# Per-tile score, softmax and normalise pipeline over two PSUM banks, row-0 LayerNorm evacuation moved to the Vector engine, and PE warm-up matmuls

A Trainium2 kernel in raw Bass, reviewed for correctness before it was run.

## The reference

~~~python
import numpy as np
import jax
import jax.numpy as jnp
def _softmax(x, axis=-1):
    return jax.nn.softmax(x, axis=axis)
def _gelu(x):
    return jax.nn.gelu(x, approximate=True)
def _silu(x):
    return jax.nn.silu(x)
def _sigmoid(x):
    return jax.nn.sigmoid(x)
def _layernorm(x, axis=-1, eps=1e-05):
    m = jnp.mean(x, axis=axis, keepdims=True)
    v = jnp.var(x, axis=axis, keepdims=True)
    return (x - m) / jnp.sqrt(v + eps)
def _scatter_add(tgt, idx, src, axis=0):
    return tgt.at[idx].add(src)
def _segment_sum(src, seg, n):
    return jax.ops.segment_sum(src, seg, n)
kernel_name = 'mk_flamingo_gated_d1_seqx_r4_5b3756'
def setup_inputs(seed: int=0):
    np.random.seed(seed)
    _w = jnp.asarray
    def _rec_inputs():
        import jax
        import jax.numpy as jnp
        _rk = jax.random.key(seed)
        x = 0.0001212 + 1 * jax.random.normal(jax.random.fold_in(_rk, 1), (8, 256, 1024), jnp.float32)
        _lenS = 256 - jax.random.randint(jax.random.fold_in(_rk, 7), (8,), 0, max(1, 256 // 4) + 1, jnp.int32)
        _lenS2 = 256 - jax.random.randint(jax.random.fold_in(_rk, 8), (8,), 0, max(1, 256 // 4) + 1, jnp.int32)
        _ctx_4096P = jax.random.normal(jax.random.fold_in(_rk, 11), (8, 16, 1024), jnp.float32)
        _ctx_4096c = jax.random.dirichlet(jax.random.fold_in(_rk, 511), 0.3 * jnp.ones((16,), jnp.float32), (8, 256))
        _ctx_4096t = jnp.einsum('bsk,bkd->bsd', _ctx_4096c, _ctx_4096P)
        _ctx_4096t = _ctx_4096t * jax.lax.rsqrt(jnp.mean(jnp.square(_ctx_4096t)) + 1e-12) * 0.953939
        ctx_4096 = -0.000125008 + 0.999885 * (_ctx_4096t + 0.3 * jax.random.normal(jax.random.fold_in(_rk, 611), (8, 256, 1024), jnp.float32))
        _g = jax.random.normal(jax.random.fold_in(_rk, 9001), (2, 1), jnp.float32)
        _g = jnp.sign(_g) * jnp.maximum(jnp.abs(_g), 1.0) + (_g == 0) * 1.0
        g_xattn = _g[0]
        g_ffn = _g[1]
        return (x, ctx_4096, g_xattn, g_ffn)
    x, ctx_4096, g_xattn, g_ffn = _rec_inputs()
    def _L0_xattn_setup():
        import jax, jax.numpy as jnp
        import numpy as np
        N, C, S = (16, 128, 1024)
        rng = jax.random.key(seed)
        k1, k2, k3 = jax.random.split(rng, 3)
        return {'key': jax.random.normal(k1, (N, C, S), dtype=jnp.float32), 'value': jax.random.normal(k2, (N, C, S), dtype=jnp.float32), 'query': jax.random.normal(k3, (N, C, S), dtype=jnp.float32)}
    _L0_xattn_all = _L0_xattn_setup()
    _L0_xattn_in = {k: v for k, v in _L0_xattn_all.items() if k in ()}
    del _L0_xattn_all
    def _L0_ffn_setup():
        import jax, jax.numpy as jnp
        import numpy as np
        _FP8_MAX = 448.0
        def _quantize_fp8(w):
            scale = jnp.maximum(jnp.max(jnp.abs(w)).astype(jnp.float32) / _FP8_MAX, 1e-12)
            w_q = (w / scale).astype(jnp.float8_e4m3fn).astype(jnp.float32)
            return (w_q, scale)
        def _fake_quant_fp8_linear(x, w_q, in_scale, w_scale):
            x_q = jnp.clip(x / in_scale, -_FP8_MAX, _FP8_MAX)
            x_dq = x_q.astype(jnp.float8_e4m3fn).astype(jnp.float32) * in_scale
            w_dq = w_q * w_scale
            return jnp.einsum('bsh,ih->bsi', x_dq, w_dq)
        key = jax.random.key(seed)
        k_x, k_g, k_u, k_d = jax.random.split(key, 4)
        B, S, H, I = (4, 512, 1024, 2752)
        x = jax.random.normal(k_x, (B, S, H), dtype=jnp.float32)
        gate = jax.random.normal(k_g, (I, H), dtype=jnp.float32) * 0.05
        up = jax.random.normal(k_u, (I, H), dtype=jnp.float32) * 0.05
        down = jax.random.normal(k_d, (H, I), dtype=jnp.float32) * 0.05
        gate_w, gate_w_scale = _quantize_fp8(gate)
        up_w, up_w_scale = _quantize_fp8(up)
        down_w, down_w_scale = _quantize_fp8(down)
        one = jnp.float32(1.0)
        return {'x': x, 'gate_w': gate_w, 'up_w': up_w, 'down_w': down_w, 'gate_w_scale': gate_w_scale, 'up_w_scale': up_w_scale, 'down_w_scale': down_w_scale, 'gate_in_scale': one, 'up_in_scale': one, 'down_in_scale': one}
    _L0_ffn_all = _L0_ffn_setup()
    _L0_ffn_in = {k: v for k, v in _L0_ffn_all.items() if k in ('gate_w', 'up_w', 'down_w', 'gate_w_scale', 'up_w_scale', 'down_w_scale', 'gate_in_scale', 'up_in_scale', 'down_in_scale')}
    del _L0_ffn_all
    return {'x': x, 'ctx_4096': ctx_4096, 'g_xattn': g_xattn, 'g_ffn': g_ffn, 'L0_ffn_gate_w': _L0_ffn_in['gate_w'], 'L0_ffn_up_w': _L0_ffn_in['up_w'], 'L0_ffn_down_w': _L0_ffn_in['down_w'], 'L0_ffn_gate_w_scale': _L0_ffn_in['gate_w_scale'], 'L0_ffn_up_w_scale': _L0_ffn_in['up_w_scale'], 'L0_ffn_down_w_scale': _L0_ffn_in['down_w_scale'], 'L0_ffn_gate_in_scale': _L0_ffn_in['gate_in_scale'], 'L0_ffn_up_in_scale': _L0_ffn_in['up_in_scale'], 'L0_ffn_down_in_scale': _L0_ffn_in['down_in_scale']}
def reference(x, ctx_4096, g_xattn, g_ffn, L0_ffn_gate_w, L0_ffn_up_w, L0_ffn_down_w, L0_ffn_gate_w_scale, L0_ffn_up_w_scale, L0_ffn_down_w_scale, L0_ffn_gate_in_scale, L0_ffn_up_in_scale, L0_ffn_down_in_scale):
    import jax
    import jax.numpy as jnp
    def _L0_xattn_ref(key, value, query):
        import jax, jax.numpy as jnp
        import numpy as np
        N, C, S = (16, 128, 1024)
        KC = key.shape[1]
        sim = jnp.einsum('ncs,nds->ncd', key, query) * KC ** (-0.5)
        sim = jax.nn.softmax(sim, axis=1)
        context = jnp.einsum('ncd,nds->ncs', sim, value)
        return context
    def _L0_ffn_ref(x, gate_w, up_w, down_w, gate_w_scale, up_w_scale, down_w_scale, gate_in_scale, up_in_scale, down_in_scale):
        import jax, jax.numpy as jnp
        import numpy as np
        _FP8_MAX = 448.0
        def _quantize_fp8(w):
            scale = jnp.maximum(jnp.max(jnp.abs(w)).astype(jnp.float32) / _FP8_MAX, 1e-12)
            w_q = (w / scale).astype(jnp.float8_e4m3fn).astype(jnp.float32)
            return (w_q, scale)
        def _fake_quant_fp8_linear(x, w_q, in_scale, w_scale):
            x_q = jnp.clip(x / in_scale, -_FP8_MAX, _FP8_MAX)
            x_dq = x_q.astype(jnp.float8_e4m3fn).astype(jnp.float32) * in_scale
            w_dq = w_q * w_scale
            return jnp.einsum('bsh,ih->bsi', x_dq, w_dq)
        gate_out = _fake_quant_fp8_linear(x, gate_w, gate_in_scale, gate_w_scale)
        up_out = _fake_quant_fp8_linear(x, up_w, up_in_scale, up_w_scale)
        hidden = jax.nn.silu(gate_out) * up_out
        return _fake_quant_fp8_linear(hidden, down_w, down_in_scale, down_w_scale)
    x = x + jnp.tanh(g_xattn[0]) * _L0_xattn_ref(ctx_4096, ctx_4096, _layernorm(x, axis=-1))
    x = x + jnp.tanh(g_ffn[0]) * _L0_ffn_ref(_layernorm(x, axis=-1), L0_ffn_gate_w, L0_ffn_up_w, L0_ffn_down_w, L0_ffn_gate_w_scale, L0_ffn_up_w_scale, L0_ffn_down_w_scale, L0_ffn_gate_in_scale, L0_ffn_up_in_scale, L0_ffn_down_in_scale)
    return x
_drawn_inputs = setup_inputs
def setup_inputs(seed=0):
    import zlib
    import numpy as np
    out = dict(_drawn_inputs(seed))
    spreads = {}
    factors = {}
    for name, (base, spread) in spreads.items():
        noise = np.random.default_rng([zlib.crc32(name.encode()), seed]).standard_normal(out[name].shape)
        drawn = base * np.exp(spread * noise) if base else spread * noise
        out[name] = jnp.asarray(drawn.astype(out[name].dtype))
    for name, factor in factors.items():
        out[name] = (out[name] * factor).astype(out[name].dtype)
    return out
~~~

## The kernel before

This version passed the check below.

~~~python
from contextlib import ExitStack
import concourse.bass as bass
from concourse import mybir
P = 128
BATCH, SEQ, DIM, INNER = 8, 256, 1024, 2752
TT = SEQ // P
KD = DIM // P
HALVES = DIM // 512
PAIRS = -(-INNER // 256)
KI = 2 * PAIRS
TAIL = INNER - (PAIRS - 1) * 256
DTAIL = INNER - (KI - 1) * P
FULL = PAIRS - 1
EPS = 1e-5
FP8_MAX = 448.0
MIN_NORMAL = 2.0 ** -6
ROUND = 2.0 ** 20
SCORE_SCALE = float(SEQ) ** -0.5
def gated_xattn_ffn(nc, x, ctx, ctx_t, scalars, gate_main, gate_tail, up_main, up_tail,
                    down_main, down_tail, out):
    f32, bf16, u16 = mybir.dt.float32, mybir.dt.bfloat16, mybir.dt.uint16
    ALU, ACT, AX = mybir.AluOpType, mybir.ActivationFunctionType, mybir.AxisListType
    es = ExitStack()
    with es:
        def sb(name, shape, dt):
            return es.enter_context(nc.sbuf_tensor(name, shape, dt))
        def ps(name):
            return es.enter_context(nc.psum_tensor(name, [P, 512], f32))
        def sem(name):
            return es.enter_context(nc.semaphore(name))
        w_gate = sb("w_gate", [P, PAIRS, KD, 256], bf16)
        w_up = sb("w_up", [P, PAIRS, KD, 256], bf16)
        w_down = sb("w_down", [P, KI, DIM], bf16)
        hq = sb("hq", [P, KI, SEQ], bf16)
        qT = sb("qT", [P, 2, KD, SEQ], bf16)
        xs = [sb(f"x_row{i}", [P, TT, DIM], f32) for i in range(2)]
        ctx_sb = sb("ctx_sb", [P, TT, DIM], f32)
        ctxT = sb("ctxT", [P, KD, SEQ], f32)
        lnT = sb("lnT", [P, KD, SEQ], f32)
        probs = lnT[:, KD - TT:KD, :]
        z = lnT[:, :, :].rearrange("p (s a) n -> p s (a n)", s=2)
        qrow = sb("qrow", [P, 2, DIM], bf16)
        stage = qrow[:, :, :].rearrange("p a n -> p (a n)").bitcast(f32).rearrange("p (s n) -> p s n", s=2)
        zmag = sb("zmag", [P, 2, DIM], bf16)
        act_sb = sb("act_sb", [P, 2, 512], f32)
        hmag = sb("hmag", [P, 2, 512], bf16)
        ident = sb("ident", [P, P], f32)
        ident_b = sb("ident_b", [P, P], bf16)
        sc = sb("sc", [P, 8], f32)
        fac = sb("fac", [P, 8], f32)
        stats = sb("stats", [P, TT, HALVES, 6], f32)
        mv = sb("mv", [P, TT, 2], f32)
        veps = sb("veps", [P, TT], f32)
        rstd = sb("rstd", [P, TT], f32)
        nhalf = sb("nhalf", [P, TT], f32)
        nm = sb("nm", [P, TT], f32)
        rs2 = sb("rs2", [P, TT, 2], f32)
        nm2 = sb("nm2", [P, TT, 2], f32)
        rs2r = sb("rs2r", [P, TT, 2], f32)
        nm2r = sb("nm2r", [P, TT, 2], f32)
        mx = sb("mx", [P, TT], f32)
        nmx = sb("nmx", [P, TT], f32)
        den = sb("den", [P, TT], f32)
        rden = sb("rden", [P, TT], f32)
        ps_gate = [ps("ps_gate0"), ps("ps_gate1")]
        ps_up = [ps("ps_up0"), ps("ps_up1")]
        ps_down = [ps("ps_down0"), ps("ps_down1")]
        ps_misc = [ps("ps_misc0"), ps("ps_misc1")]
        s_scal = sem("scalars_loaded")
        s_x = [[sem(f"x_loaded{i}_{t}") for t in range(TT)] for i in range(2)]
        s_ctx = sem("ctx_loaded")
        s_ctxt = sem("ctxT_loaded")
        s_wgu = [sem(f"gate_up_weights{p}") for p in range(PAIRS)]
        s_wd = [sem(f"down_weights{h}") for h in range(2)]
        s_store = [sem(f"out_stored{t}") for t in range(TT)]
        s_pad = sem("padding_zeroed")
        s_ident = sem("identity_zeroed")
        s_const = sem("constants_ready")
        s_tanh = sem("tanh_ready")
        s_fac = sem("factors_ready")
        s_var = sem("variance_ready")
        s_rstd = sem("rstd_ready")
        s_nm1 = sem("norm1_ready")
        s_staged = sem("ln_staged")
        s_lnx = sem("ln_transposed")
        s_lne = sem("lnT_written")
        s_score = sem("scores_done")
        s_max = sem("max_ready")
        s_exp = sem("exp_done")
        s_prob = sem("probs_ready")
        s_att = sem("attended")
        s_x1 = sem("x1_ready")
        s_nm2 = sem("norm2_ready")
        s_zmag = sem("scaled_z_ready")
        s_z = sem("z_ready")
        s_q = sem("q_ready")
        s_qx = sem("q_transposed")
        s_qe = sem("qT_written")
        s_gate = sem("gate_done")
        s_up = sem("up_done")
        s_silu = sem("silu_done")
        s_h = sem("hidden_made")
        s_hq = sem("hidden_quantised")
        s_down = sem("down_done")
        s_out = sem("out_ready")
        s_dve = sem("dve_chain")
        NG = TT * HALVES
        NJ = 2 * TT
        def first(b):
            return isinstance(b, int) and b == 0
        block = es.enter_context(nc.Block())
        @block.sync
        def _(sp):
            sp.dma_start(sc[:, :], scalars.to_broadcast([P, 8])).then_inc(s_scal, 16)
            def load_x(a, t, odd):
                sp.dma_start(xs[odd][:, t, :], x[bass.ds(a, 1), t * P:(t + 1) * P, :].rearrange("o p n -> p (o n)"))\
                    .then_inc(s_x[odd][t], 16)
            def load_ctxt(a):
                sp.dma_start(ctxT[:, :, :], ctx_t[bass.ds(a, 1), :, :, :].rearrange("o p k n -> p (o k) n"))\
                    .then_inc(s_ctxt, 16)
            def load_ctx(a):
                sp.dma_start(ctx_sb[:, :, :], ctx[bass.ds(a, 1), :, :].rearrange("o (t p) n -> p (o t) n", p=P))\
                    .then_inc(s_ctx, 16)
            def store(b, t, odd):
                sp.wait_ge(s_out, NG * b + HALVES * (t + 1))
                sp.dma_start(out[bass.ds(b, 1), t * P:(t + 1) * P, :].rearrange("o p n -> p (o n)"), xs[odd][:, t, :])\
                    .then_inc(s_store[t], 16)
            def row(b, odd, following):
                if following:
                    sp.wait_ge(s_score, b + 2)
                    load_ctxt(b + 2)
                    sp.wait_ge(s_att, NG * b + 2 * NG)
                    load_ctx(b + 2)
                for t in range(TT):
                    store(b, t, odd)
                    if following:
                        sp.wait_ge(s_store[t], 16 * b + 16)
                        load_x(b + 2, t, odd)
            for t in range(TT):
                load_x(0, t, 0)
            load_ctxt(0)
            load_ctx(0)
            for t in range(TT):
                load_x(1, t, 1)
            sp.wait_ge(s_score, 1)
            load_ctxt(1)
            sp.wait_ge(s_att, NG)
            load_ctx(1)
            with sp.Fori(0, BATCH - 3, 2) as b:
                row(b, 0, True)
                row(b + 1, 1, True)
            row(BATCH - 2, 0, False)
            row(BATCH - 1, 1, False)
            for t in range(TT):
                sp.wait_ge(s_store[t], 16 * BATCH)
        @block.gpsimd
        def _(pool):
            pool.memset(w_gate[:, FULL, :, TAIL:256], 0.0).then_inc(s_pad, 1)
            pool.memset(w_up[:, FULL, :, TAIL:256], 0.0).then_inc(s_pad, 1)
            pool.wait_ge(s_pad, 2)
            pool.memset(w_down[DTAIL:P, KI - 1, :], 0.0).then_inc(s_pad, 1)
            pool.wait_ge(s_pad, 3)
            pool.memset(nhalf[:, :], -0.5).then_inc(s_const, 1)
            pool.memset(ident[:, :], 0.0).then_inc(s_ident, 1)
            pool.memset(ident_b[:, :], 0.0).then_inc(s_ident, 1)
            pool.wait_ge(s_const, 1)
            pool.wait_ge(s_ident, 2)
            for m in (ident, ident_b):
                pool.affine_select(out=m[:, :], in_=m[:, :], compare_op=ALU.not_equal, fill=1.0,
                                   base=0, pattern=[[-1, P]], channel_multiplier=1).then_inc(s_const, 1)
            def inverse_root(n, t):
                pool.wait_ge(s_var, n + 1)
                pool.tensor_tensor(rstd[:, t:t + 1], veps[:, t:t + 1], nhalf[:, t:t + 1], ALU.pow)\
                    .then_inc(s_rstd, 1)
            def load_pair(p):
                pool.dma_start(w_gate[:, p, :, :], gate_main[:, p, :, :]).then_inc(s_wgu[p], 16)
                pool.dma_start(w_up[:, p, :, :], up_main[:, p, :, :]).then_inc(s_wgu[p], 16)
            load_pair(0)
            load_pair(1)
            for t in range(TT):
                inverse_root(t, t)
            for p in range(2, FULL):
                load_pair(p)
            pool.dma_start(w_gate[:, FULL, :, 0:TAIL], gate_tail).then_inc(s_wgu[FULL], 16)
            pool.dma_start(w_up[:, FULL, :, 0:TAIL], up_tail).then_inc(s_wgu[FULL], 16)
            for t in range(TT):
                inverse_root(TT + t, t)
            half = KI // 2
            pool.dma_start(w_down[:, 0:half, :], down_main[:, 0:half, :]).then_inc(s_wd[0], 16)
            pool.dma_start(w_down[:, half:KI - 1, :], down_main[:, half:KI - 1, :]).then_inc(s_wd[1], 16)
            pool.dma_start(w_down[0:DTAIL, KI - 1, :], down_tail).then_inc(s_wd[1], 16)
            with pool.Fori(1, BATCH) as a:
                for n in range(2 * TT):
                    inverse_root(2 * TT * a + n, n % TT)
        @block.scalar
        def _(act):
            act.wait_ge(s_scal, 16)
            act.activation(fac[:, 0:2], sc[:, 0:2], ACT.Tanh).then_inc(s_tanh, 1)
            def ln_stage(a, i, odd):
                t, h = divmod(i, HALVES)
                if h == 0:
                    act.wait_ge(s_nm1, TT * a + t + 1)
                if i >= 2:
                    act.wait_ge(s_lnx, NG * a + i - 1)
                act.activation(stage[:, i % 2, :], xs[odd][:, t, h * 512:(h + 1) * 512], ACT.Identity,
                               bias=nm[:, t:t + 1], scale=rstd[:, t:t + 1]).then_inc(s_staged, 1)
            def ln_evac(a, i):
                t, h = divmod(i, HALVES)
                act.wait_ge(s_lnx, NG * a + i + 1)
                act.activation(lnT[:, 4 * h:4 * h + 4, t * P:(t + 1) * P],
                               ps_misc[i % 2][:, :].rearrange("p (k n) -> p k n", n=P), ACT.Copy)\
                    .then_inc(s_lne, 1)
            def exps(a):
                act.wait_ge(s_max, a + 1)
                for t in range(TT):
                    e = act.activation(probs[:, t, :], ps_misc[0][:, t * SEQ:(t + 1) * SEQ], ACT.Exp,
                                       bias=nmx[:, t:t + 1], scale=SCORE_SCALE, accum_out=den[:, t:t + 1])
                e.then_inc(s_exp, 1)
            def make_z(a, j, odd):
                w, t = divmod(j, TT)
                if w == 0:
                    act.wait_ge(s_nm2, TT * a + t + 1)
                if j >= 2:
                    act.wait_ge(s_q, NJ * a + j - 1)
                act.activation(zmag[:, j % 2, :], xs[odd][:, t, :], ACT.Identity,
                               bias=nm2r[:, t, w:w + 1], scale=rs2r[:, t, w:w + 1]).then_inc(s_zmag, 1)
                act.activation(z[:, j % 2, :], xs[odd][:, t, :], ACT.Identity,
                               bias=nm2[:, t, w:w + 1], scale=rs2[:, t, w:w + 1]).then_inc(s_z, 1)
            def q_evac(a, j):
                w, t = divmod(j, TT)
                act.wait_ge(s_qx, NJ * a + j + 1)
                act.activation(qT[:, w, :, t * P:(t + 1) * P],
                               ps_misc[(j + 1) % 2][:, :].bitcast(bf16).rearrange("p (k n) -> p k n", n=P), ACT.Copy)\
                    .then_inc(s_qe, 1)
            def silu(b, p):
                act.wait_ge(s_gate, PAIRS * b + p + 1)
                if p >= 2 or not first(b):
                    act.wait_ge(s_hq, PAIRS * b + p - 1)
                act.activation(act_sb[:, p % 2, :], ps_gate[p % 2][:, :], ACT.Silu,
                               scale=fac[:, 2:3]).then_inc(s_silu, 1)
            ln_stage(0, 0, 0)
            ln_stage(0, 1, 0)
            ln_evac(0, 0)
            ln_stage(0, 2, 0)
            ln_evac(0, 1)
            ln_stage(0, 3, 0)
            ln_evac(0, 2)
            ln_evac(0, 3)
            exps(0)
            make_z(0, 0, 0)
            make_z(0, 1, 0)
            make_z(0, 2, 0)
            q_evac(0, 0)
            make_z(0, 3, 0)
            q_evac(0, 1)
            act.wait_ge(s_fac, 1)
            def row(b, odd, following):
                a = b + 1
                for p in range(PAIRS):
                    if following:
                        if p == 1:
                            ln_stage(a, 0, 1 - odd)
                            ln_stage(a, 1, 1 - odd)
                        if p == 2:
                            ln_evac(a, 0)
                            ln_evac(a, 1)
                        if p == 3:
                            ln_stage(a, 2, 1 - odd)
                            ln_stage(a, 3, 1 - odd)
                        if p == 4:
                            ln_evac(a, 2)
                            ln_evac(a, 3)
                        if p == 5:
                            exps(a)
                        if p == 8:
                            make_z(a, 0, 1 - odd)
                        if p == 9:
                            make_z(a, 1, 1 - odd)
                    silu(b, p)
                    if p == 0 and first(b):
                        q_evac(b, 2)
                        q_evac(b, 3)
                if following:
                    make_z(a, 2, 1 - odd)
                    make_z(a, 3, 1 - odd)
                    q_evac(a, 0)
                    q_evac(a, 1)
                    q_evac(a, 2)
                    q_evac(a, 3)
            row(0, 0, True)
            with act.Fori(1, BATCH - 2, 2) as b:
                row(b, 1, True)
                row(b + 1, 0, True)
            row(BATCH - 1, 1, False)
        @block.tensor
        def _(pe):
            pe.wait_ge(s_const, 3)
            def ln_transposes(a, i):
                pe.wait_ge(s_staged, NG * a + i + 1)
                if i >= 2:
                    pe.wait_ge(s_lne, NG * a + i - 1)
                elif not first(a):
                    pe.wait_ge(s_qe, NJ * a)
                for k in range(4):
                    m = pe.transpose(ps_misc[i % 2][:, k * P:(k + 1) * P], stage[:, i % 2, k * P:(k + 1) * P],
                                     ident[:, :])
                m.then_inc(s_lnx, 1)
            def scores(a):
                pe.wait_ge(s_lne, NG * a + NG)
                pe.wait_ge(s_ctxt, 16 * a + 16)
                for t in range(TT):
                    for k in range(KD):
                        m = pe.matmul(ps_misc[0][:, t * SEQ:(t + 1) * SEQ], lnT[:, k, t * P:(t + 1) * P],
                                      ctxT[:, k, :], start=(k == 0), stop=(k == KD - 1))
                m.then_inc(s_score, 1)
            def attend(a, g):
                c, h = divmod(g, HALVES)
                if g == 0:
                    pe.wait_ge(s_prob, a + 1)
                    pe.wait_ge(s_ctx, 16 * a + 16)
                if g >= 2:
                    pe.wait_ge(s_x1, NG * a + g - 1)
                for t in range(TT):
                    m = pe.matmul(ps_misc[(g + 1) % 2][:, :], probs[:, t, c * P:(c + 1) * P],
                                  ctx_sb[:, t, h * 512:(h + 1) * 512], start=(t == 0), stop=(t == TT - 1))
                m.then_inc(s_att, 1)
            def q_transposes(a, j):
                pe.wait_ge(s_q, NJ * a + j + 1)
                if j >= 2:
                    pe.wait_ge(s_qe, NJ * a + j - 1)
                else:
                    pe.wait_ge(s_x1, NG * a + NG - 1 + j)
                for k in range(KD):
                    m = pe.transpose(ps_misc[(j + 1) % 2][:, :].bitcast(bf16)[:, k * P:(k + 1) * P],
                                     qrow[:, j % 2, k * P:(k + 1) * P], ident_b[:, :])
                m.then_inc(s_qx, 1)
            def product(b, p, w):
                if p == 0:
                    pe.wait_ge(s_qe, NJ * b + TT * (w + 1))
                if w == 0:
                    pe.wait_ge(s_wgu[p], 32)
                    if p >= 2 or not first(b):
                        pe.wait_ge(s_h, PAIRS * b + p - 1)
                wt, bank, done = ((w_gate, ps_gate, s_gate), (w_up, ps_up, s_up))[w]
                for i in range(2):
                    for k in range(KD):
                        m = pe.matmul(bank[p % 2][:, i * SEQ:(i + 1) * SEQ], wt[:, p, k, i * P:(i + 1) * P],
                                      qT[:, w, k, :], start=(k == 0), stop=(k == KD - 1))
                m.then_inc(done, 1)
            def down(b, g, k0, k1):
                t, h = divmod(g, HALVES)
                if k0 == 0 and (g >= 2 or not first(b)):
                    pe.wait_ge(s_out, NG * b + g - 1)
                for k in range(k0, k1):
                    if g == 0 and k % 2 == 0:
                        pe.wait_ge(s_hq, PAIRS * b + k // 2 + 1)
                    if g == 0 and k == 0:
                        pe.wait_ge(s_wd[0], 16)
                    if g == 0 and k == KI // 2:
                        pe.wait_ge(s_wd[1], 32)
                    m = pe.matmul(ps_down[g % 2][:, :], hq[:, k, t * P:(t + 1) * P],
                                  w_down[:, k, h * 512:(h + 1) * 512], start=(k == 0), stop=(k == KI - 1))
                if k1 == KI:
                    m.then_inc(s_down, 1)
            for i in range(NG):
                ln_transposes(0, i)
            scores(0)
            for g in range(NG):
                attend(0, g)
            q_transposes(0, 0)
            q_transposes(0, 1)
            pe.wait_ge(s_pad, 3)
            def row(b, following):
                a = b + 1
                for p in range(PAIRS):
                    product(b, p, 0)
                    if p == 0 and first(b):
                        q_transposes(b, 2)
                        q_transposes(b, 3)
                    if following:
                        if p == 1:
                            ln_transposes(a, 0)
                            ln_transposes(a, 1)
                        if p == 4:
                            scores(a)
                        if p == 6:
                            attend(a, 2)
                            attend(a, 3)
                    product(b, p, 1)
                    if following:
                        if p == 3:
                            ln_transposes(a, 2)
                            ln_transposes(a, 3)
                        if p == 5:
                            attend(a, 0)
                            attend(a, 1)
                down(b, 0, 0, KI - 2)
                down(b, 1, 0, KI // 2)
                down(b, 0, KI - 2, KI)
                down(b, 1, KI // 2, KI)
                if following:
                    q_transposes(a, 0)
                    q_transposes(a, 1)
                down(b, 2, 0, KI)
                if following:
                    q_transposes(a, 2)
                down(b, 3, 0, KI)
                if following:
                    q_transposes(a, 3)
            row(0, True)
            with pe.Fori(1, BATCH - 1) as b:
                row(b, True)
            row(BATCH - 1, False)
        @block.vector
        def _(dve):
            marks = [0]
            def mark(ins):
                marks[0] += 1
                ins.then_inc(s_dve, 1)
                return marks[0]
            def need(n):
                dve.wait_ge(s_dve, n)
            def fence():
                need(marks[0])
                dve.sem_clear(s_dve)
                marks[0] = 0
            dve.wait_ge(s_scal, 16)
            need(mark(dve.reciprocal(fac[:, 5:8], sc[:, 5:8])))
            dve.scalar_tensor_tensor(out=fac[:, 2:3], in0=sc[:, 2:3], scalar=-1.0, in1=sc[:, 5:6],
                                     op0=ALU.mult, op1=ALU.mult)
            need(mark(dve.scalar_tensor_tensor(out=fac[:, 3:4], in0=sc[:, 3:4], scalar=sc[:, 6:7], in1=fac[:, 7:8],
                                               op0=ALU.mult, op1=ALU.mult)))
            need(mark(dve.tensor_scalar(fac[:, 3:4], fac[:, 3:4], -1.0, None, ALU.mult)))
            dve.wait_ge(s_tanh, 1)
            dve.scalar_tensor_tensor(out=fac[:, 4:5], in0=sc[:, 4:5], scalar=sc[:, 7:8], in1=fac[:, 1:2],
                                     op0=ALU.mult, op1=ALU.mult).then_inc(s_fac, 1)
            dve.wait_ge(s_fac, 1)
            def tile_stats(t, h, odd):
                return mark(dve.bn_stats(stats[:, t, h, :], xs[odd][:, t, h * 512:(h + 1) * 512]))
            def aggregate(t):
                return mark(dve.bn_aggr(mv[:, t, :], stats[:, t, :, :].rearrange("p h s -> p (h s)")))
            def variance(t):
                dve.tensor_scalar(veps[:, t:t + 1], mv[:, t:t + 1, 1], EPS, None, ALU.add).then_inc(s_var, 1)
            def ln1_stats(a, t, odd):
                dve.wait_ge(s_x[odd][t], 8 * a + 16 - 8 * odd)
                for h in range(HALVES):
                    n = tile_stats(t, h, odd)
                need(n)
                need(aggregate(t))
                variance(t)
            def norm1(a, t):
                dve.wait_ge(s_rstd, 2 * TT * a + t + 1)
                dve.scalar_tensor_tensor(out=nm[:, t:t + 1], in0=mv[:, t:t + 1, 0], scalar=-1.0,
                                         in1=rstd[:, t:t + 1], op0=ALU.mult, op1=ALU.mult).then_inc(s_nm1, 1)
            def norm2(a, t):
                dve.wait_ge(s_rstd, 2 * TT * a + TT + t + 1)
                n = mark(dve.tensor_scalar(rs2[:, t, :], fac[:, 5:7], rstd[:, t:t + 1], None, ALU.mult))
                need(n)
                n = mark(dve.tensor_scalar(nm2[:, t, :], rs2[:, t, :], mv[:, t:t + 1, 0], -1.0, ALU.mult, ALU.mult))
                dve.tensor_scalar(rs2r[:, t, :], rs2[:, t, :], ROUND, None, ALU.mult)
                need(n)
                dve.tensor_scalar(nm2r[:, t, :], nm2[:, t, :], ROUND, None, ALU.mult).then_inc(s_nm2, 1)
            def maxima(a):
                dve.wait_ge(s_score, a + 1)
                need(mark(dve.reduce_max(mx[:, :], ps_misc[0][:, :].rearrange("p (t c) -> p t c", t=TT), AX.X)))
                dve.tensor_scalar(nmx[:, :], mx[:, :], -SCORE_SCALE, None, ALU.mult).then_inc(s_max, 1)
            def normalise(a):
                dve.wait_ge(s_exp, a + 1)
                need(mark(dve.reciprocal(rden[:, :], den[:, :])))
                for t in range(TT):
                    last = dve.tensor_scalar(probs[:, t, :], probs[:, t, :], rden[:, t:t + 1], None, ALU.mult)
                last.then_inc(s_prob, 1)
            def residual1(a, g, odd):
                c, h = divmod(g, HALVES)
                dve.wait_ge(s_att, NG * a + g + 1)
                at = xs[odd][:, c, h * 512:(h + 1) * 512]
                return dve.scalar_tensor_tensor(out=at, in0=ps_misc[(g + 1) % 2][:, :], scalar=fac[:, 0:1], in1=at,
                                                op0=ALU.mult, op1=ALU.add).then_inc(s_x1, 1)
            def attended(a, t, odd):
                for h in range(HALVES):
                    residual1(a, t * HALVES + h, odd)
                dve.wait_ge(s_x1, NG * a + HALVES * (t + 1))
                for h in range(HALVES):
                    n = tile_stats(t, h, odd)
                need(n)
                need(aggregate(t))
                variance(t)
            at = {}
            def hidden_product(b, p):
                dve.wait_ge(s_silu, PAIRS * b + p + 1)
                dve.wait_ge(s_up, PAIRS * b + p + 1)
                v = act_sb[:, p % 2, :]
                dve.scalar_tensor_tensor(out=v, in0=ps_up[p % 2][:, :], scalar=fac[:, 3:4], in1=v,
                                         op0=ALU.mult, op1=ALU.mult).then_inc(s_h, 1)
            def hidden_exponent(b, p):
                dve.wait_ge(s_h, PAIRS * b + p + 1)
                high = act_sb[:, p % 2, :].bitcast(u16).rearrange("p (n two) -> p n two", two=2)[:, :, 1]
                at["exponent"] = mark(dve.tensor_scalar(hmag[:, p % 2, :].bitcast(u16), high, 0x7F80, 0x0040,
                                                        ALU.bitwise_and, ALU.bitwise_or))
            def hidden_range(p):
                need(at["exponent"])
                m = hmag[:, p % 2, :]
                at["magnitude"] = mark(dve.tensor_scalar(m, m, 1.5 * MIN_NORMAL, 1.5 * 2.0 ** 8, ALU.max, ALU.min))
            def hidden_add(p):
                need(at["magnitude"])
                v = act_sb[:, p % 2, :]
                at["sum"] = mark(dve.scalar_tensor_tensor(out=v, in0=hmag[:, p % 2, :], scalar=ROUND, in1=v,
                                                          op0=ALU.mult, op1=ALU.add))
            def hq_pair(p):
                return hq[:, 2 * p:2 * p + 2, :].rearrange("p a n -> p (a n)")
            def hidden_subtract(b, p):
                if p == 0 and not first(b):
                    dve.wait_ge(s_down, NG * b)
                need(at["sum"])
                at["rounded"] = mark(dve.scalar_tensor_tensor(out=hq_pair(p), in0=hmag[:, p % 2, :], scalar=-ROUND,
                                                              in1=act_sb[:, p % 2, :], op0=ALU.mult, op1=ALU.add))
            def hidden_clip(p):
                need(at["rounded"])
                dve.tensor_scalar(hq_pair(p), hq_pair(p), FP8_MAX, -FP8_MAX, ALU.min, ALU.max).then_inc(s_hq, 1)
            row_at = {}
            def row_exponent(a, j):
                dve.wait_ge(s_zmag, NJ * a + j + 1)
                m = zmag[:, j % 2, :].bitcast(u16)
                row_at["exponent", j] = mark(dve.tensor_scalar(m, m, 0x7F80, 0x0040, ALU.bitwise_and, ALU.bitwise_or))
            def row_add(a, j):
                dve.wait_ge(s_z, NJ * a + j + 1)
                need(row_at["exponent", j])
                v = z[:, j % 2, :]
                row_at["sum", j] = mark(dve.scalar_tensor_tensor(
                    out=v, in0=zmag[:, j % 2, :], scalar=1.5 * MIN_NORMAL * ROUND, in1=v, op0=ALU.max, op1=ALU.add))
            def row_subtract(a, j):
                if j >= 2:
                    dve.wait_ge(s_qx, NJ * a + j - 1)
                need(row_at["sum", j])
                row_at["rounded", j] = mark(dve.scalar_tensor_tensor(
                    out=qrow[:, j % 2, :], in0=zmag[:, j % 2, :], scalar=1.5 * MIN_NORMAL * ROUND, in1=z[:, j % 2, :],
                    op0=ALU.max, op1=ALU.subtract))
            def row_clip(j):
                need(row_at["rounded", j])
                dve.tensor_scalar(qrow[:, j % 2, :], qrow[:, j % 2, :], FP8_MAX, -FP8_MAX, ALU.min, ALU.max)\
                    .then_inc(s_q, 1)
            def residual2(b, g, odd):
                t, h = divmod(g, HALVES)
                dve.wait_ge(s_down, NG * b + g + 1)
                at = xs[odd][:, t, h * 512:(h + 1) * 512]
                dve.scalar_tensor_tensor(out=at, in0=ps_down[g % 2][:, :], scalar=fac[:, 4:5], in1=at,
                                         op0=ALU.mult, op1=ALU.add).then_inc(s_out, 1)
            for t in range(TT):
                ln1_stats(0, t, 0)
            for t in range(TT):
                norm1(0, t)
            maxima(0)
            normalise(0)
            attended(0, 0, 0)
            norm2(0, 0)
            attended(0, 1, 0)
            norm2(0, 1)
            row_exponent(0, 0)
            row_add(0, 0)
            row_exponent(0, 1)
            row_subtract(0, 0)
            row_add(0, 1)
            row_clip(0)
            row_subtract(0, 1)
            row_exponent(0, 2)
            row_clip(1)
            row_add(0, 2)
            row_exponent(0, 3)
            row_subtract(0, 2)
            row_add(0, 3)
            row_clip(2)
            row_subtract(0, 3)
            row_clip(3)
            def row(b, odd, following):
                fence()
                a = b + 1
                for p in range(PAIRS):
                    if following:
                        if p == 0:
                            ln1_stats(a, 0, 1 - odd)
                            norm1(a, 0)
                        if p == 4:
                            maxima(a)
                        if p == 6:
                            for t in range(TT):
                                attended(a, t, 1 - odd)
                    hidden_product(b, p)
                    if following and p == 2:
                        norm1(a, 1)
                    if p >= 1:
                        hidden_subtract(b, p - 1)
                    hidden_exponent(b, p)
                    if p >= 1:
                        hidden_clip(p - 1)
                    hidden_range(p)
                    if following:
                        if p == 1:
                            ln1_stats(a, 1, 1 - odd)
                        if p == 6:
                            for t in range(TT):
                                norm2(a, t)
                        if p == 4:
                            normalise(a)
                        if p == 8:
                            row_exponent(a, 0)
                        if p == 9:
                            row_add(a, 0)
                        if p == 10:
                            row_exponent(a, 1)
                    hidden_add(p)
                    if following and p == 9:
                        row_subtract(a, 0)
                if following:
                    row_clip(0)
                hidden_subtract(b, PAIRS - 1)
                hidden_clip(PAIRS - 1)
                if following:
                    row_add(a, 1)
                    row_subtract(a, 1)
                    row_exponent(a, 2)
                    row_clip(1)
                residual2(b, 0, odd)
                if following:
                    row_add(a, 2)
                    row_exponent(a, 3)
                    row_subtract(a, 2)
                residual2(b, 1, odd)
                if following:
                    row_add(a, 3)
                    row_clip(2)
                    row_subtract(a, 3)
                    row_clip(3)
                residual2(b, 2, odd)
                residual2(b, 3, odd)
            row(0, 0, True)
            with dve.Fori(1, BATCH - 2, 2) as b:
                row(b, 1, True)
                row(b + 1, 0, True)
            row(BATCH - 1, 1, False)
def kernel(x, ctx_4096, g_xattn, g_ffn, L0_ffn_gate_w, L0_ffn_up_w, L0_ffn_down_w, L0_ffn_gate_w_scale,
           L0_ffn_up_w_scale, L0_ffn_down_w_scale, L0_ffn_gate_in_scale, L0_ffn_up_in_scale, L0_ffn_down_in_scale):
    import numpy as np
    import concourse.bacc as bacc
    from concourse.bass_utils import run_bass_kernel_spmd
    def up_pairs(w):
        w = np.asarray(w)
        main = w[:FULL * 256].reshape(FULL, 256, KD, P).transpose(3, 0, 2, 1)
        tail = w[FULL * 256:].reshape(TAIL, KD, P).transpose(2, 1, 0)
        return np.ascontiguousarray(main), np.ascontiguousarray(tail)
    gate_main, gate_tail = up_pairs(L0_ffn_gate_w)
    up_main, up_tail = up_pairs(L0_ffn_up_w)
    down = np.asarray(L0_ffn_down_w)
    down_main = np.ascontiguousarray(down[:, :(KI - 1) * P].reshape(DIM, KI - 1, P).transpose(2, 1, 0))
    down_tail = np.ascontiguousarray(down[:, (KI - 1) * P:].transpose(1, 0))
    ctx = np.ascontiguousarray(np.asarray(ctx_4096))
    ctx_t = np.ascontiguousarray(ctx.reshape(BATCH, SEQ, KD, P).transpose(0, 3, 2, 1))
    scalars = np.concatenate([np.asarray(s).reshape(1, 1) for s in (
        g_xattn, g_ffn, L0_ffn_gate_w_scale, L0_ffn_up_w_scale, L0_ffn_down_w_scale,
        L0_ffn_gate_in_scale, L0_ffn_up_in_scale, L0_ffn_down_in_scale)], axis=1)
    nc = bacc.Bacc("TRN2", target_bir_lowering=False, num_devices=1)
    arrays, args = {}, []
    for name, a in (("x", np.ascontiguousarray(np.asarray(x))), ("ctx", ctx), ("ctx_t", ctx_t), ("scalars", scalars),
                    ("gate_main", gate_main), ("gate_tail", gate_tail), ("up_main", up_main),
                    ("up_tail", up_tail), ("down_main", down_main), ("down_tail", down_tail)):
        arrays[name] = a
        args.append(nc.dram_tensor(name, a.shape, mybir.dt.from_np(a.dtype), kind="ExternalInput").ap())
    args.append(nc.dram_tensor("out", (BATCH, SEQ, DIM), mybir.dt.float32, kind="ExternalOutput").ap())
    gated_xattn_ffn(nc, *args)
    r = run_bass_kernel_spmd(nc, [arrays], core_ids=[0])
    return r.results[0]["out"]
~~~

## The change

The change shortens the serial prologue and the softmax stage. Each 128-query score tile gets its own PSUM bank and its own semaphore step, so that maximum and exponential of tile 0 can proceed while tile 1 is still being computed. In row 0 the Vector engine copies the transposed LayerNorm out of PSUM while ScalarE keeps staging. Dummy bf16 matmuls into `ps_down[0]` keep the PE clock from dropping during waits.

~~~diff
--- before.py
+++ after.py
@@ -15,8 +15,9 @@
 FP8_MAX = 448.0
 MIN_NORMAL = 2.0 ** -6
 ROUND = 2.0 ** 20
 SCORE_SCALE = float(SEQ) ** -0.5
+WARM = (56, 20, 150)
 def gated_xattn_ffn(nc, x, ctx, ctx_t, scalars, gate_main, gate_tail, up_main, up_tail,
                     down_main, down_tail, out):
     f32, bf16, u16 = mybir.dt.float32, mybir.dt.bfloat16, mybir.dt.uint16
     ALU, ACT, AX = mybir.AluOpType, mybir.ActivationFunctionType, mybir.AxisListType
@@ -126,9 +127,9 @@
                 sp.dma_start(out[bass.ds(b, 1), t * P:(t + 1) * P, :].rearrange("o p n -> p (o n)"), xs[odd][:, t, :])\
                     .then_inc(s_store[t], 16)
             def row(b, odd, following):
                 if following:
-                    sp.wait_ge(s_score, b + 2)
+                    sp.wait_ge(s_score, TT * b + 2 * TT)
                     load_ctxt(b + 2)
                     sp.wait_ge(s_att, NG * b + 2 * NG)
                     load_ctx(b + 2)
                 for t in range(TT):
@@ -141,9 +142,9 @@
             load_ctxt(0)
             load_ctx(0)
             for t in range(TT):
                 load_x(1, t, 1)
-            sp.wait_ge(s_score, 1)
+            sp.wait_ge(s_score, TT)
             load_ctxt(1)
             sp.wait_ge(s_att, NG)
             load_ctx(1)
             with sp.Fori(0, BATCH - 3, 2) as b:
@@ -210,13 +211,12 @@
                 act.activation(lnT[:, 4 * h:4 * h + 4, t * P:(t + 1) * P],
                                ps_misc[i % 2][:, :].rearrange("p (k n) -> p k n", n=P), ACT.Copy)\
                     .then_inc(s_lne, 1)
             def exps(a):
-                act.wait_ge(s_max, a + 1)
                 for t in range(TT):
-                    e = act.activation(probs[:, t, :], ps_misc[0][:, t * SEQ:(t + 1) * SEQ], ACT.Exp,
-                                       bias=nmx[:, t:t + 1], scale=SCORE_SCALE, accum_out=den[:, t:t + 1])
-                e.then_inc(s_exp, 1)
+                    act.wait_ge(s_max, TT * a + t + 1)
+                    act.activation(probs[:, t, :], ps_misc[t][:, 0:SEQ], ACT.Exp, bias=nmx[:, t:t + 1],
+                                   scale=SCORE_SCALE, accum_out=den[:, t:t + 1]).then_inc(s_exp, 1)
             def make_z(a, j, odd):
                 w, t = divmod(j, TT)
                 if w == 0:
                     act.wait_ge(s_nm2, TT * a + t + 1)
@@ -237,16 +237,10 @@
                 if p >= 2 or not first(b):
                     act.wait_ge(s_hq, PAIRS * b + p - 1)
                 act.activation(act_sb[:, p % 2, :], ps_gate[p % 2][:, :], ACT.Silu,
                                scale=fac[:, 2:3]).then_inc(s_silu, 1)
-            ln_stage(0, 0, 0)
-            ln_stage(0, 1, 0)
-            ln_evac(0, 0)
-            ln_stage(0, 2, 0)
-            ln_evac(0, 1)
-            ln_stage(0, 3, 0)
-            ln_evac(0, 2)
-            ln_evac(0, 3)
+            for i in range(NG):
+                ln_stage(0, i, 0)
             exps(0)
             make_z(0, 0, 0)
             make_z(0, 1, 0)
             make_z(0, 2, 0)
@@ -309,11 +303,14 @@
                 pe.wait_ge(s_lne, NG * a + NG)
                 pe.wait_ge(s_ctxt, 16 * a + 16)
                 for t in range(TT):
                     for k in range(KD):
-                        m = pe.matmul(ps_misc[0][:, t * SEQ:(t + 1) * SEQ], lnT[:, k, t * P:(t + 1) * P],
+                        m = pe.matmul(ps_misc[t][:, 0:SEQ], lnT[:, k, t * P:(t + 1) * P],
                                       ctxT[:, k, :], start=(k == 0), stop=(k == KD - 1))
-                m.then_inc(s_score, 1)
+                    m.then_inc(s_score, 1)
+            def keep_warm(n):
+                for _ in range(n):
+                    pe.matmul(ps_down[0][:, 0:P], ident_b[:, :], ident_b[:, :], start=True, stop=True)
             def attend(a, g):
                 c, h = divmod(g, HALVES)
                 if g == 0:
                     pe.wait_ge(s_prob, a + 1)
@@ -361,13 +358,16 @@
                     m = pe.matmul(ps_down[g % 2][:, :], hq[:, k, t * P:(t + 1) * P],
                                   w_down[:, k, h * 512:(h + 1) * 512], start=(k == 0), stop=(k == KI - 1))
                 if k1 == KI:
                     m.then_inc(s_down, 1)
+            keep_warm(WARM[0])
             for i in range(NG):
                 ln_transposes(0, i)
             scores(0)
+            keep_warm(WARM[1])
             for g in range(NG):
                 attend(0, g)
+            keep_warm(WARM[2])
             q_transposes(0, 0)
             q_transposes(0, 1)
             pe.wait_ge(s_pad, 3)
             def row(b, following):
@@ -459,18 +459,18 @@
                 n = mark(dve.tensor_scalar(nm2[:, t, :], rs2[:, t, :], mv[:, t:t + 1, 0], -1.0, ALU.mult, ALU.mult))
                 dve.tensor_scalar(rs2r[:, t, :], rs2[:, t, :], ROUND, None, ALU.mult)
                 need(n)
                 dve.tensor_scalar(nm2r[:, t, :], nm2[:, t, :], ROUND, None, ALU.mult).then_inc(s_nm2, 1)
-            def maxima(a):
-                dve.wait_ge(s_score, a + 1)
-                need(mark(dve.reduce_max(mx[:, :], ps_misc[0][:, :].rearrange("p (t c) -> p t c", t=TT), AX.X)))
-                dve.tensor_scalar(nmx[:, :], mx[:, :], -SCORE_SCALE, None, ALU.mult).then_inc(s_max, 1)
-            def normalise(a):
-                dve.wait_ge(s_exp, a + 1)
-                need(mark(dve.reciprocal(rden[:, :], den[:, :])))
-                for t in range(TT):
-                    last = dve.tensor_scalar(probs[:, t, :], probs[:, t, :], rden[:, t:t + 1], None, ALU.mult)
-                last.then_inc(s_prob, 1)
+            def maxima(a, t):
+                dve.wait_ge(s_score, TT * a + t + 1)
+                need(mark(dve.reduce_max(mx[:, t:t + 1], ps_misc[t][:, 0:SEQ], AX.X)))
+                dve.tensor_scalar(nmx[:, t:t + 1], mx[:, t:t + 1], -SCORE_SCALE, None, ALU.mult).then_inc(s_max, 1)
+            def normalise(a, t):
+                dve.wait_ge(s_exp, TT * a + t + 1)
+                need(mark(dve.reciprocal(rden[:, t:t + 1], den[:, t:t + 1])))
+                last = dve.tensor_scalar(probs[:, t, :], probs[:, t, :], rden[:, t:t + 1], None, ALU.mult)
+                if t == TT - 1:
+                    last.then_inc(s_prob, 1)
             def residual1(a, g, odd):
                 c, h = divmod(g, HALVES)
                 dve.wait_ge(s_att, NG * a + g + 1)
                 at = xs[odd][:, c, h * 512:(h + 1) * 512]
@@ -548,10 +548,17 @@
             for t in range(TT):
                 ln1_stats(0, t, 0)
             for t in range(TT):
                 norm1(0, t)
-            maxima(0)
-            normalise(0)
+            for i in range(NG):
+                t, h = divmod(i, HALVES)
+                dve.wait_ge(s_lnx, i + 1)
+                dve.tensor_copy(lnT[:, 4 * h:4 * h + 4, t * P:(t + 1) * P],
+                                ps_misc[i % 2][:, :].rearrange("p (k n) -> p k n", n=P)).then_inc(s_lne, 1)
+            for t in range(TT):
+                maxima(0, t)
+            for t in range(TT):
+                normalise(0, t)
             attended(0, 0, 0)
             norm2(0, 0)
             attended(0, 1, 0)
             norm2(0, 1)
@@ -579,9 +586,10 @@
                         if p == 0:
                             ln1_stats(a, 0, 1 - odd)
                             norm1(a, 0)
                         if p == 4:
-                            maxima(a)
+                            for t in range(TT):
+                                maxima(a, t)
                         if p == 6:
                             for t in range(TT):
                                 attended(a, t, 1 - odd)
                     hidden_product(b, p)
@@ -599,9 +607,10 @@
                         if p == 6:
                             for t in range(TT):
                                 norm2(a, t)
                         if p == 4:
-                            normalise(a)
+                            for t in range(TT):
+                                normalise(a, t)
                         if p == 8:
                             row_exponent(a, 0)
                         if p == 9:
                             row_add(a, 0)
~~~

## The check

The check is the build for the chip, then a run in the instruction-level simulator with its race detector on. The run must end, and the outputs must be finite and agree with the reference within bounds. The ways it can end:

A. it passes
B. a data race: two accesses to the same memory (SBUF, PSUM or DRAM) that nothing orders, a PSUM bank conflict among them
C. a semaphore race: a wait that different increments can meet, or an increment or clear that is not ordered with a wait and can change what the wait sees
D. deadlock or hang: instructions wait on each other for ever, whether the build finds the cycle, the simulator stops, or the run times out
E. NaN or inf turns up in an output or on the way
F. wrong values: finite, but they differ from the reference by more than the check allows
G. a read of memory that was never written or still holds another tile's data, or an access out of bounds
H. the build refuses the kernel: no space, an operand or instruction that the hardware rules do not allow, or a check of the builder such as low-precision accumulation
I. the chip stops the program with an error

## The review, before the run

**Score tile 1 against Exp of tile 0 (least trust).**
- `probs = lnT[:, KD - TT:KD, :]` makes `probs[:, 0, :]` the same bytes as `lnT[:, 6, 0:256]`, and `probs[:, 1, :]` the same bytes as `lnT[:, 7, 0:256]`.
- `scores` reads `lnT[:, k, t * P:(t + 1) * P]`, so tile t=1 reads `lnT[:, 6, 128:256]` at k=6. Those bytes lie inside `probs[:, 0, :]`.
- In the old code one `s_score` increment followed all sixteen matmuls, so every read of `lnT` was over before any exponential. Now `m.then_inc(s_score, 1)` sits inside the t loop.
- For row 0 the chain is: tile 0's last matmul sets `s_score` to 1; `maxima(0, 0)` waits for 1 and sets `s_max` to 1; `exps` waits for `TT * a + t + 1` = 1 and writes `lnT[:, 6, 0:256]`.
- Tile 1's increment to 2 appears nowhere in that chain. DVE waits for it only in `maxima(0, 1)`, after `s_max` is already 1. PE never waits on ACT between the two tiles.
- So the ACT write and the PE read of `lnT[:, 6, 128:256]` are unordered.
- The window is real. While PE runs k=0..5 of tile 1, DVE needs only one 256-column `reduce_max` and a one-column scale before Exp may start.
- If Exp wins, tile 1's scores take exponentials in place of normalised activations.
- The pattern recurs in every row, since `row` calls the same `scores(a)`, `maxima(a, t)` and `exps(a)`.
- Exp of tile 1 is safe: it needs `s_max` = 2a+2, hence `s_score` = 2a+2. `normalise(a, 0)` follows `maxima(a, 1)` on DVE, so it is ordered too.

**PSUM banks: safe.**
- Scores enter both `ps_misc` banks after `s_lne` reaches `NG * a + NG`, so all four evacuations are done.
- `attend` overwrites the banks after `s_prob`, which follows both exponentials.
- `maxima(a, 1)` and Exp of tile 0 may overlap, but they read different banks.

**Row-0 evacuation on DVE: safe.**
- Each copy waits `s_lnx` at i+1 and increments `s_lne`. PE waits `i - 1` before reusing a bank and 4 before scores.
- ACT's first `s_lne` increment, for row 1, depends on PE having passed the wait for 4. The two incrementing engines are therefore ordered.
- Staging waits `s_lnx` at i-1 before reusing a `stage` slot, as before.
- The shapes match: `[P, 4, 128]` fp32 on both sides.

**Counts: safe.**
- `s_score`, `s_max` and `s_exp` now step by 2 per row. SP waits `TT` for row 0 and `TT * b + 2 * TT` before reloading `ctxT`, which is the full count of row b+1.
- `s_prob` stays at one per row, through `if t == TT - 1`.
- The new `mark`/`need` pairs stay between the fences.

**Warm-up matmuls: safe.**
- They follow `pe.wait_ge(s_const, 3)`, so `ident_b` is ready.
- They write `ps_down[0]` with start and stop set. Nobody reads that bank until `down(0, 0, ...)` restarts it on the same engine.

**Deadlock: none found.** In row 0, ACT stages, PE transposes and DVE copies without a cycle. At p=4, DVE takes both maxima and then needs `silu(b, 4)`, which ACT issues before `exps(a)` at p=5. PE issues `scores(a)` between the two products of p=4.

**Numerics and uninitialised reads.** Without the overlap, the arithmetic is the old one per tile. `mx`, `nmx`, `den` and `rden` columns are each written before use. Overwritten activations would still be finite, so wrong values are the fallback if the race goes unreported.

A fix would keep `probs` out of `lnT`, or hold the first Exp until `s_score` reaches `TT * a + TT`.

Chances: A 4%, B 88%, C 1%, D 1%, E 1%, F 4%, G 0%, H 1%, I 0%.
Forecast: B.

## The result

The version failed with a data race.

~~~text
RaceCondition: Single-core race (core 0)
WRITE(lnT) without proper synchronization with prior op READ(lnT) which is PE instruction #87, but this WRITE is only synchronized with PE instructions through #80.
Prior Instruction I-729 :  PE Matmult out=[dt.float32@ps_misc1_set:[[512, 128], [1, 256]]] in=[dt.float32@ctxT_set+1536:[[2048, 128], [1, 256]], dt.float32@lnT_set+1664:[[2048, 128], [1, 128]]] start_tensor_calc=False stop_tensor_calc=False tile_size=(128, 128) tile_position=(0, 0) 
Current Instruction I-263 : ACT Activation wait:S[max_ready]>=1 out=[dt.float32@lnT_set+1536:[[2048, 128], [1, 256]], dt.float32@den_set:[[2, 128], [1, 1]]] in=[dt.float32@ps_misc0_set:[[512, 128], [1, 256]], dt.float32@nmx_set:[[2, 128], [1, 1]], 0.0625, 0] func=ActivationFunctionType.Exp  update:S[exp_done]++1
~~~

## The repair

A later version passed the same check. Against the failing version:

~~~diff
--- before.py
+++ after.py
@@ -38,10 +38,10 @@
         ctx_sb = sb("ctx_sb", [P, TT, DIM], f32)
         ctxT = sb("ctxT", [P, KD, SEQ], f32)
         lnT = sb("lnT", [P, KD, SEQ], f32)
-        probs = lnT[:, KD - TT:KD, :]
         z = lnT[:, :, :].rearrange("p (s a) n -> p s (a n)", s=2)
         qrow = sb("qrow", [P, 2, DIM], bf16)
         stage = qrow[:, :, :].rearrange("p a n -> p (a n)").bitcast(f32).rearrange("p (s n) -> p s n", s=2)
+        probs = stage[:, 1, :].rearrange("p (t c) -> p t c", t=TT)
         zmag = sb("zmag", [P, 2, DIM], bf16)
         act_sb = sb("act_sb", [P, 2, 512], f32)
         hmag = sb("hmag", [P, 2, 512], bf16)
~~~

## Which parts matter

Each of these was run through the same check:

- only the part of the repair at lines 45 to 45 (from `zmag = sb("zmag", [P, 2, DIM], bf16)`) of the failing version: passed the check

## Why

**The lines that cause it.** `probs = lnT[:, KD - TT:KD, :]` places the softmax output in blocks 6 and 7 of `lnT`. The score matmuls read that same tensor: `lnT[:, k, t * P:(t + 1) * P]`. The change moved `m.then_inc(s_score, 1)` inside the t loop. It also made `exps` wait for `TT * a + t + 1` on `s_max`, so Exp of tile 0 no longer depends on the tile 1 matmuls.

**Reading the message.**
- The read is at `lnT_set+1664`. Each `lnT` block is 256 elements, so 1664 = 6·256 + 128, which is k=6 and t=1. `ctxT_set+1536` gives k=6 again, and `ps_misc1_set` gives t=1.
- The write covers `lnT_set+1536`, 256 elements, that is 1536 to 1791. This is `probs[:, 0, :]`. Column 0 of `den` and `S[max_ready]>=1` identify it as `exps(0)` at t=0.
- The read covers 1664 to 1791, so it lies wholly inside the write.
- The PE numbers fit a count from one that leaves out waits: 56 warm-up matmuls, 16 transposes and 8 matmuls of score tile 0 make 80. Tile 1 at k=6 is the seventh after that, #87.

**Order of events.** PE instruction #80 sets `s_score` to 1. `maxima(0, 0)` on DVE sets `s_max` to 1. ACT's Exp may then write. Nothing on that path waits for `s_score` at 2, so the write is ordered after #80 but not after #87. In the earlier version a single increment followed all sixteen score matmuls, so sharing the bytes was sound.

**The repair.** The line that counts is `probs = stage[:, 1, :].rearrange("p (t c) -> p t c", t=TT)`. Run alone, that insertion passed. It rebinds the Python name after the old view was made, so Exp, normalisation and `attend` all use the new bytes. Removing the old `probs = lnT[...]` line is only tidying, because a view that nothing uses makes no access.

This is a cure. Exp no longer writes bytes that any score matmul reads, and the tile-by-tile overlap stays. The new home is the second slot of `stage`, which is also `qrow[:, 1, :]`. Existing waits order its uses:
- The last transposes that read the slot precede `s_lnx`, the evacuation, `s_lne`, the scores and hence both exponentials.
- `attend` reads `probs` before its `s_att` increments. DVE waits for all of them in `residual1` before `row_subtract` writes `qrow[:, 1, :]`.
- `ln_stage` of the next row comes after `q_evac` on ACT, which has waited `s_qx` for the last transpose of that slot.

The PSUM split, the DVE evacuation of row 0, the new counts and the warm-up matmuls stayed in the passing version. They are not faults under this check.

**Not settled.** The report names only row 0. The code gives every later row the same missing edge, but no message shows it. Whether Exp would in fact have overtaken the matmul is not shown. Making the first Exp wait for `s_score` at `TT * a + TT` should also restore the order, at the cost of the overlap between Exp of tile 0 and the matmuls of tile 1 (not run).

## On a chip

It could do harm: if ScalarE's Exp lands before the k=6 matmul of score tile 1 has read its operand, that tile contracts exponentials in place of normalised activations and the output is finite but wrong. This rests on the code and on the Trainium skill's page "Trainium Architecture — The Big Picture", which says the engines run in parallel, synchronise only through semaphores, and that unsynchronised access to the same memory is a real hazard. How often the chip would lose the race is not shown by anything here.

## The review in hindsight

The forecast and the cause were both right. The deciding step was resolving the alias to index ranges: `probs[:, 0, :]` is `lnT[:, 6, 0:256]`, and tile 1 reads `lnT[:, 6, 128:256]` at k=6. The review then followed `s_score` = 1 through `s_max` = 1 to the Exp and observed that the increment to 2 appears nowhere on that path. The tool named exactly this pair, with k=6 and `max_ready` at 1.

The review also separated the dangerous exponential from the harmless writes to `probs`. Exp of tile 1 needs both score tiles, and `normalise(a, 0)` follows `maxima(a, 1)` on DVE, so neither can meet a pending score read. Its first suggested fix, moving `probs` out of `lnT`, is the one that passed. It named no free place for the buffer; the second `stage` slot would have been found by listing which scratch is idle between the last LayerNorm transpose and the second `row_subtract`.

## What to carry to other kernels

When one completion signal for a group is split into a signal per tile, list everything the old signal ordered, not only the result it announced. Here it also held back a writer whose output buffer is a view of the other tiles' input. For each view made by slicing, bitcast or rearrange, write out the byte ranges and check each write that the split lets start earlier against every read of the original tensor that may still be pending. Moving the view to scratch can remove the race and keep the overlap; check that the scratch's earlier accesses are ordered before the first new write, and that its next writer is ordered after the last read of the new data.
